# Ordering and PSUM placement in a four-layer conditional-residual kernel: routing matmuls against the shared MLP, layer-1 up/gate banks, and the expert weight ring

A Trainium2 kernel in raw Bass, reviewed for correctness before it was run.

## The reference

~~~python
import numpy as np
import jax
import jax.numpy as jnp
def _softmax(x, axis=-1):
    return jax.nn.softmax(x, axis=axis)
def _gelu(x):
    return jax.nn.gelu(x, approximate=True)
def _silu(x):
    return jax.nn.silu(x)
def _sigmoid(x):
    return jax.nn.sigmoid(x)
def _layernorm(x, axis=-1, eps=1e-05):
    m = jnp.mean(x, axis=axis, keepdims=True)
    v = jnp.var(x, axis=axis, keepdims=True)
    return (x - m) / jnp.sqrt(v + eps)
def _scatter_add(tgt, idx, src, axis=0):
    return tgt.at[idx].add(src)
def _segment_sum(src, seg, n):
    return jax.ops.segment_sum(src, seg, n)
kernel_name = 'mk_cond_resid_d4_seqx_r8_c0ff93'
def setup_inputs(seed: int=0):
    np.random.seed(seed)
    _w = jnp.asarray
    def _rec_inputs():
        import jax
        import jax.numpy as jnp
        _rk = jax.random.key(seed)
        x = 7.22e-05 + 1 * jax.random.normal(jax.random.fold_in(_rk, 1), (32, 32, 128), jnp.float32)
        _lenS = 32 - jax.random.randint(jax.random.fold_in(_rk, 7), (32,), 0, max(1, 32 // 4) + 1, jnp.int32)
        _lenS2 = 32 - jax.random.randint(jax.random.fold_in(_rk, 8), (32,), 0, max(1, 32 // 4) + 1, jnp.int32)
        cond_8 = -0.104238 + 1.01173 * jax.random.normal(jax.random.fold_in(_rk, 11), (32, 8), jnp.float32)
        return (x, cond_8)
    x, cond_8 = _rec_inputs()
    def _L0_cond_setup():
        import jax, jax.numpy as jnp
        import numpy as np
        TOP_K = 2
        NUM_MOE_LAYERS = 12
        def _gemma_mlp(x, gate_w, up_w, down_w):
            g = jnp.einsum('bsh,hi->bsi', x, gate_w)
            u = jnp.einsum('bsh,hi->bsi', x, up_w)
            return jnp.einsum('bsi,ih->bsh', jax.nn.gelu(g, approximate=True) * u, down_w)
        key = jax.random.key(seed)
        ks = jax.random.split(key, 8)
        B, S, H, I, E = (32, 32, 128, 512, 8)
        std = 0.02
        return {'x': jax.random.normal(ks[0], (B, S, H), jnp.float32), 'router_logits': jax.random.normal(ks[1], (B, E), jnp.float32), 'skill_gate': jax.random.normal(ks[2], (E, H, I), jnp.float32) * std, 'skill_up': jax.random.normal(ks[3], (E, H, I), jnp.float32) * std, 'skill_down': jax.random.normal(ks[4], (E, I, H), jnp.float32) * std, 'shared_gate': jax.random.normal(ks[5], (H, I), jnp.float32) * std, 'shared_up': jax.random.normal(ks[6], (H, I), jnp.float32) * std, 'shared_down': jax.random.normal(ks[7], (I, H), jnp.float32) * std}
    _L0_cond_all = _L0_cond_setup()
    _L0_cond_in = {k: v for k, v in _L0_cond_all.items() if k in ('skill_gate', 'skill_up', 'skill_down', 'shared_gate', 'shared_up', 'shared_down')}
    del _L0_cond_all
    def _L1_cond_setup():
        import jax, jax.numpy as jnp
        import numpy as np
        B, S, D = (16, 256, 128)
        E, H = (8, 256)
        key = jax.random.key(seed)
        ks = jax.random.split(key, 8)
        scale = 0.02
        x = jax.random.normal(ks[0], (B, S, D), dtype=jnp.float32)
        opcode_onehot = jax.random.uniform(ks[1], (B, E), dtype=jnp.float32)
        W_up = jax.random.normal(ks[2], (E, H, D), dtype=jnp.float32) * scale
        b_up = jnp.zeros((E, H), dtype=jnp.float32)
        W_gate = jax.random.normal(ks[3], (E, H, D), dtype=jnp.float32) * scale
        b_gate = jnp.zeros((E, H), dtype=jnp.float32)
        W_down = jax.random.normal(ks[4], (E, D, H), dtype=jnp.float32) * scale
        b_down = jnp.zeros((E, D), dtype=jnp.float32)
        return {'x': x, 'opcode_onehot': opcode_onehot, 'W_up': W_up, 'b_up': b_up, 'W_gate': W_gate, 'b_gate': b_gate, 'W_down': W_down, 'b_down': b_down}
    _L1_cond_all = _L1_cond_setup()
    _L1_cond_in = {k: v for k, v in _L1_cond_all.items() if k in ('W_up', 'b_up', 'W_gate', 'b_gate', 'W_down', 'b_down')}
    del _L1_cond_all
    def _L2_cond_setup():
        import jax, jax.numpy as jnp
        import numpy as np
        key = jax.random.key(seed)
        k1, k2, k3, k4, k5 = jax.random.split(key, 5)
        B, N, T, O, G = (32, 32, 128, 128, 8)
        x = jax.random.normal(k1, (B, N, T), dtype=jnp.float32)
        y = jax.random.uniform(k2, (B, G), dtype=jnp.float32)
        weight = jax.random.normal(k3, (G, O, T), dtype=jnp.float32) * (1.0 / np.sqrt(T))
        mask = jax.random.uniform(k4, (O, T), dtype=jnp.float32)
        bias = jax.random.normal(k5, (O,), dtype=jnp.float32)
        return {'x': x, 'y': y, 'weight': weight, 'mask': mask, 'bias': bias}
    _L2_cond_all = _L2_cond_setup()
    _L2_cond_in = {k: v for k, v in _L2_cond_all.items() if k in ('weight', 'mask', 'bias')}
    del _L2_cond_all
    def _L3_cond_setup():
        import jax, jax.numpy as jnp
        import numpy as np
        R = 16
        ALPHA = 32.0
        SCALING = ALPHA / R
        key = jax.random.key(seed)
        ks = jax.random.split(key, 6)
        B, T, C, O, E = (16, 1500, 128, 128, 8)
        x = jax.random.normal(ks[0], (B, T, C), dtype=jnp.float32)
        w = jax.random.uniform(ks[1], (B, E), dtype=jnp.float32)
        W_base = jax.random.normal(ks[2], (O, C), dtype=jnp.float32) * 0.02
        b_base = jax.random.normal(ks[3], (O,), dtype=jnp.float32) * 0.02
        As = jax.random.normal(ks[4], (E, R, C), dtype=jnp.float32) * 0.02
        Bs = jax.random.normal(ks[5], (E, O, R), dtype=jnp.float32) * 0.02
        return {'x': x, 'w': w, 'W_base': W_base, 'b_base': b_base, 'As': As, 'Bs': Bs}
    _L3_cond_all = _L3_cond_setup()
    _L3_cond_in = {k: v for k, v in _L3_cond_all.items() if k in ('W_base', 'b_base', 'As', 'Bs')}
    del _L3_cond_all
    return {'x': x, 'cond_8': cond_8, 'L0_cond_skill_gate': _L0_cond_in['skill_gate'], 'L0_cond_skill_up': _L0_cond_in['skill_up'], 'L0_cond_skill_down': _L0_cond_in['skill_down'], 'L0_cond_shared_gate': _L0_cond_in['shared_gate'], 'L0_cond_shared_up': _L0_cond_in['shared_up'], 'L0_cond_shared_down': _L0_cond_in['shared_down'], 'L1_cond_W_up': _L1_cond_in['W_up'], 'L1_cond_b_up': _L1_cond_in['b_up'], 'L1_cond_W_gate': _L1_cond_in['W_gate'], 'L1_cond_b_gate': _L1_cond_in['b_gate'], 'L1_cond_W_down': _L1_cond_in['W_down'], 'L1_cond_b_down': _L1_cond_in['b_down'], 'L2_cond_weight': _L2_cond_in['weight'], 'L2_cond_mask': _L2_cond_in['mask'], 'L2_cond_bias': _L2_cond_in['bias'], 'L3_cond_W_base': _L3_cond_in['W_base'], 'L3_cond_b_base': _L3_cond_in['b_base'], 'L3_cond_As': _L3_cond_in['As'], 'L3_cond_Bs': _L3_cond_in['Bs']}
def reference(x, cond_8, L0_cond_skill_gate, L0_cond_skill_up, L0_cond_skill_down, L0_cond_shared_gate, L0_cond_shared_up, L0_cond_shared_down, L1_cond_W_up, L1_cond_b_up, L1_cond_W_gate, L1_cond_b_gate, L1_cond_W_down, L1_cond_b_down, L2_cond_weight, L2_cond_mask, L2_cond_bias, L3_cond_W_base, L3_cond_b_base, L3_cond_As, L3_cond_Bs):
    import jax
    import jax.numpy as jnp
    def _L0_cond_ref(x, router_logits, skill_gate, skill_up, skill_down, shared_gate, shared_up, shared_down):
        import jax, jax.numpy as jnp
        import numpy as np
        TOP_K = 2
        NUM_MOE_LAYERS = 12
        def _gemma_mlp(x, gate_w, up_w, down_w):
            g = jnp.einsum('bsh,hi->bsi', x, gate_w)
            u = jnp.einsum('bsh,hi->bsi', x, up_w)
            return jnp.einsum('bsi,ih->bsh', jax.nn.gelu(g, approximate=True) * u, down_w)
        B = x.shape[0]
        E = skill_gate.shape[0]
        rw = jax.nn.softmax(router_logits.astype(jnp.float32), axis=-1)
        w, sel = jax.lax.top_k(rw, TOP_K)
        w = w / w.sum(axis=-1, keepdims=True)
        w = w.astype(x.dtype)
        scale = 1.0 / NUM_MOE_LAYERS
        w = scale * w + (1.0 - scale) * jax.lax.stop_gradient(w)
        dense_w = jnp.zeros((B, E), x.dtype).at[jnp.arange(B)[:, None], sel].add(w)
        def step(acc, params):
            g, u, d, we = params
            return (acc + we[:, None, None] * _gemma_mlp(x, g, u, d), None)
        out, _ = jax.lax.scan(step, jnp.zeros_like(x), (skill_gate, skill_up, skill_down, dense_w.T))
        out = out + _gemma_mlp(x, shared_gate, shared_up, shared_down)
        return out
    def _L1_cond_ref(x, opcode_onehot, W_up, b_up, W_gate, b_gate, W_down, b_down):
        import jax, jax.numpy as jnp
        import numpy as np
        B, S, D = (16, 256, 128)
        E, H = (8, 256)
        expert = jnp.argmax(opcode_onehot, axis=-1)
        wu, bu = (W_up[expert], b_up[expert])
        wg, bg = (W_gate[expert], b_gate[expert])
        wd, bd = (W_down[expert], b_down[expert])
        up = jnp.einsum('bsd,bhd->bsh', x, wu) + bu[:, None, :]
        gate = jnp.einsum('bsd,bhd->bsh', x, wg) + bg[:, None, :]
        hidden = jax.nn.silu(up) * gate
        out = jnp.einsum('bsh,bdh->bsd', hidden, wd) + bd[:, None, :]
        return out
    def _L2_cond_ref(x, y, weight, mask, bias):
        import jax, jax.numpy as jnp
        import numpy as np
        masked_w = weight * mask[None, :, :]
        w_bot = jnp.einsum('bg,got->bot', y, masked_w)
        return jnp.einsum('bnt,bot->bno', x, w_bot) + bias
    def _L3_cond_ref(x, w, W_base, b_base, As, Bs):
        import jax, jax.numpy as jnp
        import numpy as np
        R = 16
        ALPHA = 32.0
        SCALING = ALPHA / R
        out = jnp.einsum('btc,oc->bto', x, W_base) + b_base
        h = jnp.einsum('btc,erc->bter', x, As)
        lora = jnp.einsum('bter,eor,be->bto', h, Bs, w)
        return out + lora * SCALING
    x = x + _L0_cond_ref(x, cond_8, L0_cond_skill_gate, L0_cond_skill_up, L0_cond_skill_down, L0_cond_shared_gate, L0_cond_shared_up, L0_cond_shared_down)
    x = x + _L1_cond_ref(x, cond_8, L1_cond_W_up, L1_cond_b_up, L1_cond_W_gate, L1_cond_b_gate, L1_cond_W_down, L1_cond_b_down)
    x = x + _L2_cond_ref(x, cond_8, L2_cond_weight, L2_cond_mask, L2_cond_bias)
    x = x + _L3_cond_ref(x, cond_8, L3_cond_W_base, L3_cond_b_base, L3_cond_As, L3_cond_Bs)
    return x
_drawn_inputs = setup_inputs
def setup_inputs(seed=0):
    import zlib
    import numpy as np
    out = dict(_drawn_inputs(seed))
    spreads = {'L1_cond_b_up': (0.0, 0.8), 'L1_cond_b_gate': (0.0, 0.8), 'L1_cond_b_down': (0.0, 0.8)}
    factors = {'L0_cond_skill_gate': 7.196,
     'L0_cond_skill_up': 7.141,
     'L0_cond_skill_down': 7.162,
     'L0_cond_shared_gate': 5.395,
     'L0_cond_shared_up': 5.312,
     'L0_cond_shared_down': 5.3,
     'L1_cond_W_up': 7.103,
     'L1_cond_W_gate': 6.989,
     'L1_cond_W_down': 6.492,
     'L3_cond_b_base': 49.488,
     'L2_cond_bias': 8.0}
    for name, (base, spread) in spreads.items():
        noise = np.random.default_rng([zlib.crc32(name.encode()), seed]).standard_normal(out[name].shape)
        drawn = base * np.exp(spread * noise) if base else spread * noise
        out[name] = jnp.asarray(drawn.astype(out[name].dtype))
    for name, factor in factors.items():
        out[name] = (out[name] * factor).astype(out[name].dtype)
    return out
~~~

## The kernel before

This version deadlocked:

~~~text
DeadlockException: Deadlock detected!
simulate(): machine quiescent with 44 timeline(s) still parked — deadlock:
  core 0 I-1462: parked on DeviceAcquire { device: Engine { engine: PE, component: WAIT_STAGE }, role: OTHER, parts: DeviceParts { mask: 65535, mode: 0 } }
  core 0 I-1462: parked on SemWait { wait: SyncWait { sync_type: semaphore, id: 127, ant_name: Some("hidden_done"), wait_mode: sem_ge_imm, wait_value: Some(1), wait_reg: None }, receive_overhead_ns: 29 }
  core 0 I-1464: parked on DeviceAcquire { device: Engine { engine: PE, component: WAIT_STAGE }, role: OTHER, parts: DeviceParts { mask: 65535, mode: 0 } }
  core 0 I-1465: parked on DeviceAcquire { device: Engine { engine: PE, component: WAIT_STAGE }, role: OTHER, parts: DeviceParts { mask: 65535, mode: 0 } }
  core 0 I-1466: parked on DeviceAcquire { device: Engine { engine: PE, component: WAIT_STAGE }, role: OTHER, parts: DeviceParts { mask: 65535, mode: 0 } }
  core 0 I-1468: parked on DeviceAcquire { device: Engine { engine: PE, component: WAIT_STAGE }, role: OTHER, parts: DeviceParts { mask: 65535, mode: 0 } }
  core 0 I-1469: parked on DeviceAcquire { device: Engine { engine: PE, component: WAIT_STAGE }, role: OTHER, parts: DeviceParts { mask: 65535, mode: 0 } }
  core 0 I-1471: parked on DeviceAcquire { device: Engine { engine: PE, component: WAIT_STAGE }, role: OTHER, parts: DeviceParts { mask: 65535, mode: 0 } }
[cut]
~~~

~~~python
from contextlib import ExitStack
import concourse.bass as bass
from concourse import mybir
from concourse.alu_op_type import AluOpType as ALU
F32 = mybir.dt.float32
I32 = mybir.dt.int32
ACT = mybir.ActivationFunctionType
AX_X = mybir.AxisListType.X
P = 128
B, N, E = 32, 32, 8
TOK = B * N
I0, I1 = 512, 256
C0, C1 = I0 // P, I1 // P
TOP0, TOP1 = 2, 1
T = 4
TN = T * N
TILES0 = (TOP0 * B + E * (T - 1)) // T
TILES1 = (TOP1 * B + E * (T - 1)) // T
SLOTS0, SLOTS1 = T * TILES0, T * TILES1
SLOTS = SLOTS0 + SLOTS1
COLS = (B + T) * N
R = 16
GU0 = 2 * I0
W0 = GU0 + C0 * P
W1 = 2 * I1 + C1 * P + 8
UP1, GATE1, DOWN1, BUP1 = 0, I1, 2 * I1, 2 * I1 + C1 * P
BGATE1, BDOWN1 = BUP1 + C1, BUP1 + 2 * C1
RING1 = 4
W2 = E * P + P + 1
W3 = 3 * P + 1
HALF = TOK // 2
SH = 2 * C0
MIX = 1.0 / 12
SCALING = 2.0
XS = 4
K_TRI = 0
K_THR = K_TRI + E * E
K_TILE = K_THR + E
K_SLOT = K_TILE + TILES0
K_SPARE = K_SLOT + SLOTS0
K_UPPER = K_SPARE + SLOTS
K_ONES = K_UPPER + B
K_BCOL = K_ONES + P
K_ALL = K_BCOL + 1
def whole(first, end, step):
    assert (end - first) % step == 0
    return first, end - step + 1, step
def constants():
    import numpy as np
    c = np.zeros((B, K_ALL), np.float32)
    c[:, K_TRI:K_THR] = np.tril(np.ones((E, E)), -1).reshape(-1)
    c[:, K_THR:K_TILE] = T * np.arange(E)
    c[:, K_TILE:K_SLOT] = np.arange(TILES0)
    c[:, K_SLOT:K_SPARE] = 1 + np.arange(SLOTS0)
    c[:, K_SPARE:K_UPPER] = N * (B + np.arange(SLOTS) % T)
    c[:, K_UPPER:K_ONES] = np.triu(np.ones((B, B)), 1)
    c[:, K_ONES:K_BCOL] = 1.0
    c[:, K_BCOL] = N * np.arange(B)
    return c
def build(nc, consts, cond, condT, xT, shared, experts0, experts1, l2, l3, outT):
    with ExitStack() as ctx:
        def sb(name, shape, dt=F32):
            return ctx.enter_context(nc.sbuf_tensor(name, shape, dt))
        def sem(name):
            return ctx.enter_context(nc.semaphore(name))
        k = sb("k", [B, K_ALL])
        x0 = sb("x0", [P, COLS])
        x1 = sb("x1", [P, COLS])
        x2 = sb("x2", [P, COLS])
        x3 = sb("x3", [P, TOK])
        x4 = sb("x4", [P, TOK])
        wsh = sb("wsh", [P, W0])
        we0 = sb("we0", [P, E * W0])
        gu_st = [sb(f"gu_st{i}", [P, GU0]) for i in range(2)]
        dn_st = [sb(f"dn_st{i}", [P, C0 * P]) for i in range(2)]
        we1 = [sb(f"we1_{i}", [P, W1]) for i in range(RING1)]
        w2 = sb("w2", [P, W2])
        wm2 = sb("wm2", [P, E * P])
        w3 = sb("w3", [P, W3])
        y_bc = sb("y_bc", [P, E * B])
        y_er = sb("y_er", [P, B])
        xg = [sb(f"xg{i}", [P, TN]) for i in range(2)]
        act_o = [sb(f"act_o{i}", [P, HALF]) for i in range(2)]
        hid = [sb(f"hid{i}", [P, HALF]) for i in range(2)]
        xs = [sb(f"xs{i}", [P, HALF]) for i in range(XS)]
        hw = [sb(f"hw{i}", [P, HALF]) for i in range(2)]
        v = sb("v", [B, 2, E])
        mx = sb("mx", [B, 1])
        cm = sb("cm", [B, E])
        ex = sb("ex", [B, E])
        esum = sb("esum", [B, 1])
        erec = sb("erec", [B, 1])
        gt = sb("gt", [B, 2, E, E])
        eq = sb("eq", [B, 2, E, E])
        rank = sb("rank", [B, 2, E])
        chosen = sb("chosen", [B, 2, E])
        wm = sb("wm", [B, E])
        den = sb("den", [B, 1])
        drec = sb("drec", [B, 1])
        wn = sb("wn", [B, E])
        wpart = sb("wpart", [B, E])
        wsel = sb("wsel", [B, E])
        more = sb("more", [B, 2 * E, E])
        ntile = sb("ntile", [B, 2, E])
        before = sb("before", [B, 2, E, E])
        start = sb("start", [B, 2, E])
        pos = sb("pos", [B, 2, E])
        pos1 = sb("pos1", [B, 2, E])
        hit = sb("hit", [B, SLOTS, E])
        hitw = sb("hitw", [B, SLOTS0, E])
        at = sb("at", [B, SLOTS])
        atw = sb("atw", [B, SLOTS0])
        w_slot = sb("w_slot", [P, SLOTS0])
        empty = sb("empty", [1, SLOTS])
        spare = sb("spare", [1, SLOTS])
        slot_col = sb("slot_col", [1, SLOTS], I32)
        below = sb("below", [1, TILES0 + TILES1, E])
        ecount = sb("ecount", [1, TILES0 + TILES1])
        tile_col = sb("tile_col", [1, TILES0], I32)
        tile_e1 = sb("tile_e1", [1, TILES1], I32)
        bank = [ctx.enter_context(nc.psum_tensor(f"bank{i}", [P, 512], F32)) for i in range(8)]
        gate_ps = [bank[0], bank[2]]
        up_ps = [bank[1], bank[3]]
        y_ps = [bank[4], bank[5]]
        half_ps = [bank[6], bank[7]]
        route_ps = bank[5]
        R_PRE, R_CNT, R_IDX, R_OCC, R_W = 0, 16, 32, 32 + SLOTS, 32 + 2 * SLOTS
        k_in = sem("k_in")
        cond_in = sem("cond_in")
        y_in = sem("y_in")
        x_in = [sem(f"x_in{h}") for h in range(2)]
        sh_in = sem("sh_in")
        shd_in = sem("shd_in")
        we0_in = sem("we0_in")
        we1_in = [sem(f"we1_in{i}") for i in range(RING1)]
        w2_in = sem("w2_in")
        w3_in = sem("w3_in")
        out_done = sem("out_done")
        spare_set = sem("spare_set")
        dve_step = sem("dve_step")
        centred = sem("centred")
        exped = sem("exped")
        chosen_set = sem("chosen_set")
        counted = sem("counted")
        at_set = sem("at_set")
        slotted = sem("slotted")
        tables_set = sem("tables_set")
        gate_ready = sem("gate_ready")
        up_ready = sem("up_ready")
        act_done = sem("act_done")
        hidden_done = sem("hidden_done")
        y_ready = sem("y_ready")
        x1_set = sem("x1_set")
        gu_staged = sem("gu_staged")
        dn_staged = sem("dn_staged")
        gathered = sem("gathered")
        scattered = sem("scattered")
        up1_ready = sem("up1_ready")
        gate1_ready = sem("gate1_ready")
        act1_done = sem("act1_done")
        hidden1_done = sem("hidden1_done")
        y1_ready = sem("y1_ready")
        gathered1 = sem("gathered1")
        scattered1 = sem("scattered1")
        wm2_set = sem("wm2_set")
        xs_ready = sem("xs_ready")
        l2_step = sem("l2_step")
        l2_ready = sem("l2_ready")
        x3_ready = sem("x3_ready")
        low_ready = sem("low_ready")
        hw_ready = sem("hw_ready")
        l3_ready = sem("l3_ready")
        x4_ready = sem("x4_ready")
        def blocks(ap):
            return ap.rearrange("p (b n) -> p b n", n=N)
        def columns(eng, regs, table, first, highest):
            eng.load(regs, table[0:1, bass.ds(first, len(regs))])
            return [eng.snap(r, min_val=0, max_val=highest) for r in regs]
        block = ctx.enter_context(nc.Block())
        @block.sync
        def _(sp):
            sp.dma_start(x0[:, 0:HALF], xT[:, 0:HALF]).then_inc(x_in[0], 16)
            sp.dma_start(wsh[:, 0:GU0], shared[:, 0:GU0]).then_inc(sh_in, 16)
            sp.dma_start(wsh[:, GU0:W0], shared[:, GU0:W0]).then_inc(shd_in, 16)
            sp.dma_start(x0[:, HALF:TOK], xT[:, HALF:TOK]).then_inc(x_in[1], 16)
            for e in range(E):
                sp.dma_start(we0[:, e * W0:(e + 1) * W0], experts0[e]).then_inc(we0_in, 16)
            sp.dma_start(w2[:], l2).then_inc(w2_in, 16)
            sp.dma_start(w3[:], l3).then_inc(w3_in, 16)
            reg = sp.alloc_register("sp_expert")
            sp.wait_ge(tables_set, 1)
            def load1(t, slot):
                expert, = columns(sp, [reg], tile_e1, t, E - 1)
                sp.dma_start(we1[slot][:], experts1[bass.ds(expert, 1)].rearrange("a p w -> (a p) w")) \
                  .then_inc(we1_in[slot], 16)
            for t in range(RING1):
                load1(t, t)
            rounds = (TILES1 - RING1) // RING1
            with sp.Fori(*whole(RING1, RING1 * (1 + rounds), RING1)) as t0:
                for i in range(RING1):
                    sp.wait_ge(y1_ready, t0 + (i - RING1 + 1))
                    load1(t0 + i, i)
            for t in range(RING1 * (1 + rounds), TILES1):
                sp.wait_ge(y1_ready, t - RING1 + 1)
                load1(t, t % RING1)
            for h in range(2):
                sp.wait_ge(x4_ready, h + 1)
                sp.dma_start(outT[:, h * HALF:(h + 1) * HALF], x4[:, h * HALF:(h + 1) * HALF]).then_inc(out_done, 16)
            sp.wait_ge(out_done, 32)
        @block.gpsimd
        def _(pool):
            for x in (x0, x1):
                last = pool.memset(x[:, TOK:COLS], 0.0)
            last.then_inc(spare_set, 1)
            pool.wait_ge(spare_set, 1)
            pool.wait_ge(w2_in, 16)
            pool.tensor_tensor(wm2[:].rearrange("p (g o) -> p g o", g=E),
                               w2[:, 0:E * P].rearrange("p (g o) -> p g o", g=E),
                               w2[:, E * P:E * P + P].unsqueeze(1).broadcast_to([P, E, P]),
                               ALU.mult).then_inc(wm2_set, 1)
            regs = [pool.alloc_register(f"pool_slot{j}") for j in range(T)]
            for h in range(2):
                pool.wait_ge(x_in[h], 16)
            pool.wait_ge(tables_set, 1)
            def gather(x, t, first, buf, done):
                cols = columns(pool, regs, slot_col, first + t * T, COLS - N)
                for j, col in enumerate(cols):
                    last = pool.tensor_copy(buf[:, j * N:(j + 1) * N], x[:, bass.ds(col, N)])
                last.then_inc(done, 1)
            for t in range(2):
                gather(x0, t, 0, xg[t], gathered)
            with pool.Fori(*whole(2, TILES0, 2)) as t0:
                for i in range(2):
                    pool.wait_ge(up_ready, t0 + (i + SH - 1))
                    gather(x0, t0 + i, 0, xg[i], gathered)
            pool.wait_ge(scattered, TILES0)
            for t in range(2):
                gather(x1, t, SLOTS0, xg[t], gathered1)
            with pool.Fori(*whole(2, TILES1, 2)) as t0:
                for i in range(2):
                    pool.wait_ge(gate1_ready, t0 + (i - 1))
                    gather(x1, t0 + i, SLOTS0, xg[i], gathered1)
        @block.scalar
        def _(act):
            act.dma_start(v[:, 1, :], cond).then_inc(cond_in, 16)
            act.dma_start(k[:], consts).then_inc(k_in, 16)
            act.dma_start(y_bc[:], condT.rearrange("g b -> (g b)").unsqueeze(0).broadcast_to([P, E * B])) \
               .then_inc(y_in, 16)
            act.dma_start(y_er[:], condT.unsqueeze(1).broadcast_to([E, R, B])).then_inc(y_in, 16)
            act.wait_ge(centred, 1)
            act.activation(ex[:], cm[:], ACT.Exp, accum_out=esum[:]).then_inc(exped, 1)
            def gelu(q, i, free=True):
                act.wait_ge(gate_ready, q + 1)
                if free:
                    act.wait_ge(hidden_done, q - 1)
                act.activation(act_o[i][:], gate_ps[i][:], ACT.Gelu_apprx_tanh).then_inc(act_done, 1)
            reg = act.alloc_register("act_expert")
            def stage_down(t, i, free=True):
                if free:
                    act.wait_ge(y_ready, t + (SH - 1))
                col, = columns(act, [reg], tile_col, t, (E - 1) * W0)
                act.copy(dn_st[i][:], we0[:, bass.ds(col + GU0, C0 * P)]).then_inc(dn_staged, 1)
            for q in range(SH):
                gelu(q, q % 2, q >= 2)
            act.wait_ge(tables_set, 1)
            act.wait_ge(we0_in, 16 * E)
            stage_down(0, 0, False)
            gelu(SH, 0)
            stage_down(1, 1, False)
            with act.Fori(*whole(1, TILES0 - 1, 2)) as t0:
                for i in range(2):
                    gelu(t0 + (i + SH), (1 + i) % 2)
                    stage_down(t0 + (i + 1), i)
            gelu(SH + TILES0 - 1, 1)
            def silu(t, slot, i, free=True):
                act.wait_ge(up1_ready, t + 1)
                if free:
                    act.wait_ge(hidden1_done, t - 1)
                for c in range(C1):
                    last = act.activation(act_o[i][:, c * TN:(c + 1) * TN],
                                          gate_ps[i][:, c * TN:(c + 1) * TN], ACT.Silu,
                                          bias=we1[slot][:, BUP1 + c:BUP1 + c + 1])
                last.then_inc(act1_done, 1)
            for t in range(2):
                silu(t, t, t, False)
            with act.Fori(*whole(2, TILES1, RING1)) as t0:
                for i in range(RING1):
                    silu(t0 + i, (2 + i) % RING1, i % 2)
        @block.vector
        def _(dve):
            steps = [0]
            def then(ins):
                steps[0] += 1
                ins.then_inc(dve_step, 1)
                dve.wait_ge(dve_step, steps[0])
            tri = k[:, K_TRI:K_THR].rearrange("b (e f) -> b e f", e=E).unsqueeze(1).broadcast_to([B, 2, E, E])
            other = v[:].unsqueeze(2).broadcast_to([B, 2, E, E])
            own = v[:].unsqueeze(3).broadcast_to([B, 2, E, E])
            dve.wait_ge(cond_in, 16)
            then(dve.reduce_max(mx[:], v[:, 1, :], AX_X))
            dve.tensor_scalar(cm[:], v[:, 1, :], mx[:, 0:1], None, ALU.subtract).then_inc(centred, 1)
            dve.wait_ge(exped, 1)
            then(dve.reciprocal(erec[:], esum[:]))
            then(dve.tensor_scalar(v[:, 0, :], ex[:], erec[:, 0:1], None, ALU.mult))
            dve.wait_ge(k_in, 16)
            dve.tensor_tensor(gt[:], other, own, ALU.is_gt)
            then(dve.tensor_tensor(eq[:], other, own, ALU.is_equal))
            then(dve.tensor_tensor(eq[:], eq[:], tri, ALU.mult))
            then(dve.tensor_tensor(gt[:], gt[:], eq[:], ALU.add))
            then(dve.reduce_sum(rank[:], gt[:], AX_X))
            dve.tensor_scalar(chosen[:, 0, :], rank[:, 0, :], float(TOP0), None, ALU.is_lt)
            then(dve.tensor_scalar(chosen[:, 1, :], rank[:, 1, :], float(TOP1), None, ALU.is_lt))
            dve.tensor_tensor(wm[:], v[:, 0, :], chosen[:, 0, :], ALU.mult).then_inc(chosen_set, 1)
            dve.wait_ge(chosen_set, 1)
            then(dve.reduce_sum(den[:], wm[:], AX_X))
            then(dve.reciprocal(drec[:], den[:]))
            then(dve.tensor_scalar(wn[:], wm[:], drec[:, 0:1], None, ALU.mult))
            then(dve.tensor_scalar(wpart[:], wn[:], 1.0 - MIX, None, ALU.mult))
            dve.scalar_tensor_tensor(out=wsel[:], in0=wn[:], scalar=MIX, in1=wpart[:], op0=ALU.mult, op1=ALU.add)
            dve.wait_ge(counted, 1)
            then(dve.tensor_tensor(more[:],
                                   route_ps[0:B, R_CNT:R_CNT + 2 * E].unsqueeze(2).broadcast_to([B, 2 * E, E]),
                                   k[:, K_THR:K_TILE].unsqueeze(1).broadcast_to([B, 2 * E, E]), ALU.is_gt))
            then(dve.reduce_sum(ntile[:].rearrange("b l e -> b (l e)"), more[:], AX_X))
            then(dve.tensor_tensor(before[:], ntile[:].unsqueeze(2).broadcast_to([B, 2, E, E]), tri, ALU.mult))
            then(dve.reduce_sum(start[:], before[:], AX_X))
            then(dve.scalar_tensor_tensor(out=pos[:], in0=start[:], scalar=float(T),
                                          in1=route_ps[0:B, R_PRE:R_PRE + 2 * E].rearrange("b (l e) -> b l e", l=2),
                                          op0=ALU.mult, op1=ALU.add))
            then(dve.scalar_tensor_tensor(out=pos1[:], in0=pos[:], scalar=1.0, in1=chosen[:],
                                          op0=ALU.add, op1=ALU.mult))
            for layer, first, n in ((0, 0, SLOTS0), (1, SLOTS0, SLOTS1)):
                last = dve.tensor_tensor(hit[:, first:first + n, :],
                                         pos1[:, layer, :].unsqueeze(1).broadcast_to([B, n, E]),
                                         k[:, K_SLOT:K_SLOT + n].unsqueeze(2).broadcast_to([B, n, E]), ALU.is_equal)
            then(last)
            dve.reduce_sum(at[:], hit[:], AX_X)
            then(dve.tensor_tensor(hitw[:], hit[:, 0:SLOTS0, :], wsel[:].unsqueeze(1).broadcast_to([B, SLOTS0, E]),
                                   ALU.mult))
            dve.reduce_sum(atw[:], hitw[:], AX_X).then_inc(at_set, 1)
            for layer, first, n in ((0, 0, TILES0), (1, TILES0, TILES1)):
                last = dve.tensor_tensor(below[:, first:first + n, :],
                                         start[0:1, layer, :].unsqueeze(1).broadcast_to([1, n, E]),
                                         k[0:1, K_TILE:K_TILE + n].unsqueeze(2).broadcast_to([1, n, E]), ALU.is_le)
            then(last)
            then(dve.reduce_sum(ecount[:], below[:], AX_X))
            dve.tensor_scalar(tile_col[:], ecount[:, 0:TILES0], -1.0, float(W0), ALU.add, ALU.mult)
            dve.tensor_scalar(tile_e1[:], ecount[:, TILES0:], -1.0, None, ALU.add)
            dve.wait_ge(slotted, 1)
            dve.tensor_copy(w_slot[:], route_ps[:, R_W:R_W + SLOTS0])
            then(dve.tensor_scalar(empty[:], route_ps[0:1, R_OCC:R_OCC + SLOTS], -1.0, 1.0, ALU.mult, ALU.add))
            then(dve.tensor_tensor(spare[:], empty[:], k[0:1, K_SPARE:K_UPPER], ALU.mult))
            dve.tensor_tensor(slot_col[:], spare[:], route_ps[0:1, R_IDX:R_IDX + SLOTS], ALU.add) \
               .then_inc(tables_set, 1)
            def hidden(q, i, free=True):
                dve.wait_ge(act_done, q + 1)
                dve.wait_ge(up_ready, q + 1)
                if free:
                    dve.wait_ge(y_ready, q - 1)
                dve.tensor_tensor(hid[i][:], act_o[i][:], up_ps[i][:], ALU.mult).then_inc(hidden_done, 1)
            expert_reg = dve.alloc_register("dve_expert")
            slot_regs = [dve.alloc_register(f"dve_slot{j}") for j in range(T)]
            def stage_gu(t, i, free=True):
                if free:
                    dve.wait_ge(up_ready, t + (SH - 1))
                col, = columns(dve, [expert_reg], tile_col, t, (E - 1) * W0)
                dve.tensor_copy(gu_st[i][:], we0[:, bass.ds(col, GU0)]).then_inc(gu_staged, 1)
            def scatter(t, i, free=True):
                cols = columns(dve, slot_regs, slot_col, t * T, COLS - N)
                dve.wait_ge(y_ready, t + (SH + 1))
                if free:
                    dve.wait_ge(scattered, t)
                for j, col in enumerate(cols):
                    last = dve.scalar_tensor_tensor(
                        out=x1[:, bass.ds(col, N)], in0=y_ps[i][:, j * N:(j + 1) * N],
                        scalar=w_slot[:, bass.ds(t * T + j, 1)], in1=x1[:, bass.ds(col, N)],
                        op0=ALU.mult, op1=ALU.add)
                last.then_inc(scattered, 1)
            def shared_sum(h):
                dve.wait_ge(y_ready, C0 * (h + 1))
                cut = slice(h * HALF, (h + 1) * HALF)
                dve.tensor_tensor(x1[:, cut], x0[:, cut], half_ps[h][:], ALU.add).then_inc(x1_set, 1)
            for q in range(SH - 1):
                hidden(q, q % 2, q >= 2)
                if q == C0 + 1:
                    shared_sum(0)
            dve.wait_ge(we0_in, 16 * E)
            dve.wait_ge(tables_set, 1)
            stage_gu(0, 0, False)
            stage_gu(1, 1, False)
            hidden(SH - 1, 1)
            shared_sum(1)
            hidden(SH, 0)
            stage_gu(2, 0)
            hidden(SH + 1, 1)
            dve.wait_ge(x1_set, 2)
            dve.wait_ge(spare_set, 1)
            scatter(0, 0, False)
            stage_gu(3, 1)
            with dve.Fori(*whole(2, TILES0 - 2, 2)) as t0:
                for i in range(2):
                    hidden(t0 + (i + SH), i)
                    scatter(t0 + (i - 1), 1 - i)
                    stage_gu(t0 + (i + 2), i)
            for t in range(TILES0 - 2, TILES0):
                hidden(SH + t, t % 2)
                scatter(t - 1, (t - 1) % 2)
            scatter(TILES0 - 1, (TILES0 - 1) % 2)
            def hidden1(t, slot, i, free=True):
                dve.wait_ge(act1_done, t + 1)
                dve.wait_ge(gate1_ready, t + 1)
                if free:
                    dve.wait_ge(y1_ready, t - 1)
                for c in range(C1):
                    cut = slice(c * TN, (c + 1) * TN)
                    last = dve.scalar_tensor_tensor(
                        out=hid[i][:, cut], in0=gate_ps[i][:, GATE1 + c * TN:GATE1 + (c + 1) * TN],
                        scalar=we1[slot][:, BGATE1 + c:BGATE1 + c + 1], in1=act_o[i][:, cut],
                        op0=ALU.add, op1=ALU.mult)
                last.then_inc(hidden1_done, 1)
            def scatter1(t, slot, i):
                cols = columns(dve, slot_regs, slot_col, t * T + SLOTS0, COLS - N)
                dve.wait_ge(y1_ready, t + 1)
                for j, col in enumerate(cols):
                    last = dve.scalar_tensor_tensor(
                        out=x2[:, bass.ds(col, N)], in0=y_ps[i][:, j * N:(j + 1) * N],
                        scalar=we1[slot][:, BDOWN1:BDOWN1 + 1], in1=x1[:, bass.ds(col, N)],
                        op0=ALU.add, op1=ALU.add)
                last.then_inc(scattered1, 1)
            for t in range(2):
                hidden1(t, t, t, False)
            scatter1(0, 0, 0)
            with dve.Fori(*whole(2, TILES1, RING1)) as t0:
                for i in range(RING1):
                    hidden1(t0 + i, (2 + i) % RING1, i % 2)
                    dve.wait_ge(scattered1, t0 + (i - 1))
                    scatter1(t0 + (i - 1), (1 + i) % RING1, 1 - i % 2)
            dve.wait_ge(scattered1, TILES1 - 1)
            scatter1(TILES1 - 1, (TILES1 - 1) % RING1, 1)
            dve.wait_ge(y_in, 32)
            dve.wait_ge(scattered1, TILES1)
            for h in range(2):
                cut = slice(h * HALF, (h + 1) * HALF)
                for g in range(E):
                    n = h * E + g
                    if n >= XS:
                        dve.wait_ge(l2_step, n - XS + 1)
                    by = y_bc[:, g * B + h * B // 2:g * B + (h + 1) * B // 2]
                    dve.tensor_tensor(blocks(xs[n % XS][:]), blocks(x2[:, cut]),
                                      by.unsqueeze(2).broadcast_to([P, B // 2, N]), ALU.mult).then_inc(xs_ready, 1)
                if h == 0:
                    continue
                for g in range(2):
                    cut = slice(g * HALF, (g + 1) * HALF)
                    dve.wait_ge(l2_ready, g + 1)
                    if g == 0:
                        dve.wait_ge(w2_in, 16)
                    dve.scalar_tensor_tensor(out=x3[:, cut], in0=half_ps[g][:], scalar=w2[:, W2 - 1:W2],
                                             in1=x2[:, cut], op0=ALU.add, op1=ALU.add).then_inc(x3_ready, 1)
            dve.wait_ge(w3_in, 16)
            for h in range(2):
                dve.wait_ge(low_ready, h + 1)
                by = y_er[:, h * B // 2:(h + 1) * B // 2]
                dve.scalar_tensor_tensor(out=blocks(hw[h][:]), in0=blocks(up_ps[h][:]), scalar=SCALING,
                                         in1=by.unsqueeze(2).broadcast_to([P, B // 2, N]),
                                         op0=ALU.mult, op1=ALU.mult).then_inc(hw_ready, 1)
            dve.wait_ge(x3_ready, 2)
            for h in range(2):
                cut = slice(h * HALF, (h + 1) * HALF)
                dve.wait_ge(l3_ready, h + 1)
                dve.scalar_tensor_tensor(out=x4[:, cut], in0=gate_ps[h][:], scalar=w3[:, W3 - 1:W3],
                                         in1=x3[:, cut], op0=ALU.add, op1=ALU.add).then_inc(x4_ready, 1)
        @block.tensor
        def _(pe):
            pe.wait_ge(k_in, 16)
            pe.wait_ge(chosen_set, 1)
            flat = chosen[:].rearrange("b l e -> b (l e)")
            pe.matmul(route_ps[0:B, R_PRE:R_PRE + 2 * E], k[:, K_UPPER:K_ONES], flat, start=True, stop=True)
            pe.matmul(route_ps[0:B, R_CNT:R_CNT + 2 * E], k[:, K_ONES:K_ONES + B], flat, start=True, stop=True) \
              .then_inc(counted, 1)
            def shared_gu(q):
                h, c = divmod(q, C0)
                moving = x0[:, h * HALF:(h + 1) * HALF]
                if q >= 2:
                    pe.wait_ge(hidden_done, q - 1)
                pe.matmul(gate_ps[q % 2][:], wsh[:, c * P:(c + 1) * P], moving,
                          start=True, stop=True).then_inc(gate_ready, 1)
                pe.matmul(up_ps[q % 2][:], wsh[:, I0 + c * P:I0 + (c + 1) * P], moving,
                          start=True, stop=True).then_inc(up_ready, 1)
            def shared_down(q):
                h, c = divmod(q, C0)
                pe.wait_ge(hidden_done, q + 1)
                pe.matmul(half_ps[h][:], wsh[:, GU0 + c * P:GU0 + (c + 1) * P], hid[q % 2][:],
                          start=(c == 0), stop=(c == C0 - 1)).then_inc(y_ready, 1)
            def tile_gu(t, i):
                pe.wait_ge(gu_staged, t + 1)
                pe.wait_ge(gathered, t + 1)
                pe.wait_ge(hidden_done, t + (SH - 1))
                for ps, first, ready in ((gate_ps, 0, gate_ready), (up_ps, I0, up_ready)):
                    for c in range(C0):
                        last = pe.matmul(ps[i][:, c * TN:(c + 1) * TN],
                                         gu_st[i][:, first + c * P:first + (c + 1) * P], xg[i][:],
                                         start=True, stop=True)
                    last.then_inc(ready, 1)
            def tile_down(t, i, free=True):
                pe.wait_ge(dn_staged, t + 1)
                pe.wait_ge(hidden_done, t + (SH + 1))
                if free:
                    pe.wait_ge(scattered, t - 1)
                for c in range(C0):
                    last = pe.matmul(y_ps[i][:, 0:TN], dn_st[i][:, c * P:(c + 1) * P],
                                     hid[i][:, c * TN:(c + 1) * TN], start=(c == 0), stop=(c == C0 - 1))
                last.then_inc(y_ready, 1)
            pe.wait_ge(x_in[0], 16)
            pe.wait_ge(sh_in, 16)
            shared_gu(0)
            pe.wait_ge(shd_in, 16)
            for q in range(1, SH):
                if q == C0:
                    pe.wait_ge(x_in[1], 16)
                shared_gu(q)
                shared_down(q - 1)
                if q == 1:
                    pe.wait_ge(at_set, 1)
                    pe.matmul(route_ps[0:1, R_IDX:R_IDX + SLOTS], k[:, K_BCOL:K_BCOL + 1], at[:],
                              start=True, stop=True)
                    pe.matmul(route_ps[0:1, R_OCC:R_OCC + SLOTS], k[:, K_ONES:K_ONES + 1], at[:],
                              start=True, stop=True)
                    pe.matmul(route_ps[:, R_W:R_W + SLOTS0], k[:, K_ONES:K_ONES + P], atw[:],
                              start=True, stop=True).then_inc(slotted, 1)
            tile_gu(0, 0)
            shared_down(SH - 1)
            tile_gu(1, 1)
            tile_down(0, 0, False)
            with pe.Fori(*whole(1, TILES0 - 1, 2)) as t0:
                for i in range(2):
                    tile_gu(t0 + (i + 1), i)
                    tile_down(t0 + i, 1 - i)
            tile_down(TILES0 - 1, 1)
            def tile_ug1(t, slot, i, free=True):
                if free:
                    pe.wait_ge(hidden1_done, t - 1)
                pe.wait_ge(gathered1, t + 1)
                for first, ready in ((UP1, up1_ready), (GATE1, gate1_ready)):
                    for c in range(C1):
                        last = pe.matmul(gate_ps[i][:, first + c * TN:first + (c + 1) * TN],
                                         we1[slot][:, first + c * P:first + (c + 1) * P], xg[i][:],
                                         start=True, stop=True)
                    last.then_inc(ready, 1)
            def tile_down1(t, slot, i, free=True):
                pe.wait_ge(hidden1_done, t + 1)
                if free:
                    pe.wait_ge(scattered1, t - 1)
                for c in range(C1):
                    last = pe.matmul(y_ps[i][:, 0:TN], we1[slot][:, DOWN1 + c * P:DOWN1 + (c + 1) * P],
                                     hid[i][:, c * TN:(c + 1) * TN], start=(c == 0), stop=(c == C1 - 1))
                last.then_inc(y1_ready, 1)
            for t in range(2):
                pe.wait_ge(we1_in[t], 16)
                tile_ug1(t, t, t, False)
            tile_down1(0, 0, 0, False)
            rounds = (TILES1 - 2) // RING1
            with pe.Fori(*whole(1, 1 + rounds * RING1, RING1)) as t0:
                for i in range(RING1):
                    slot = (2 + i) % RING1
                    pe.wait_ge(we1_in[slot], (t0 + (i + 1 - slot)) * (16 // RING1) + 16)
                    tile_ug1(t0 + (i + 1), slot, i % 2)
                    tile_down1(t0 + i, (1 + i) % RING1, 1 - i % 2)
            tile_down1(TILES1 - 1, (TILES1 - 1) % RING1, 1)
            pe.wait_ge(wm2_set, 1)
            for h in range(2):
                for g in range(E):
                    n = h * E + g
                    pe.wait_ge(xs_ready, n + 1)
                    last = pe.matmul(half_ps[h][:], wm2[:, g * P:(g + 1) * P], xs[n % XS][:],
                                     start=(g == 0), stop=(g == E - 1)).then_inc(l2_step, 1)
                    if g == E - 1:
                        pe.wait_ge(l2_step, n + 1)
                        pe.sem_inc(l2_ready, 1)
            pe.wait_ge(w3_in, 16)
            for h in range(2):
                moving = x3[:, h * HALF:(h + 1) * HALF]
                pe.wait_ge(x3_ready, h + 1)
                pe.matmul(up_ps[h][:], w3[:, P:2 * P], moving, start=True, stop=True).then_inc(low_ready, 1)
                pe.matmul(gate_ps[h][:], w3[:, 0:P], moving, start=True, stop=False)
            for h in range(2):
                pe.wait_ge(hw_ready, h + 1)
                pe.matmul(gate_ps[h][:], w3[:, 2 * P:3 * P], hw[h][:], start=False, stop=True).then_inc(l3_ready, 1)
def kernel(x, cond_8, L0_cond_skill_gate, L0_cond_skill_up, L0_cond_skill_down, L0_cond_shared_gate,
           L0_cond_shared_up, L0_cond_shared_down, L1_cond_W_up, L1_cond_b_up, L1_cond_W_gate, L1_cond_b_gate,
           L1_cond_W_down, L1_cond_b_down, L2_cond_weight, L2_cond_mask, L2_cond_bias, L3_cond_W_base,
           L3_cond_b_base, L3_cond_As, L3_cond_Bs):
    import numpy as np
    import concourse.bacc as bacc
    from concourse.bass_utils import run_bass_kernel_spmd
    def chunked(w):
        w = np.asarray(w)
        c = w.reshape(*w.shape[:-2], -1, P, w.shape[-1])
        return np.swapaxes(c, -3, -2).reshape(*w.shape[:-2], P, -1)
    t = lambda a: np.swapaxes(np.asarray(a), -1, -2)
    col = lambda a: np.asarray(a)[..., None]
    arrays = {
        "consts": constants(),
        "cond": np.asarray(cond_8),
        "condT": t(cond_8),
        "xT": np.asarray(x).reshape(TOK, P).T,
        "shared": np.concatenate([np.asarray(L0_cond_shared_gate), np.asarray(L0_cond_shared_up),
                                  chunked(L0_cond_shared_down)], -1),
        "experts0": np.concatenate([np.asarray(L0_cond_skill_gate), np.asarray(L0_cond_skill_up),
                                    chunked(L0_cond_skill_down)], -1),
        "experts1": np.concatenate([t(L1_cond_W_up), t(L1_cond_W_gate), chunked(t(L1_cond_W_down)),
                                    chunked(col(L1_cond_b_up)), chunked(col(L1_cond_b_gate)),
                                    chunked(col(L1_cond_b_down)), np.zeros((E, P, 3), np.float32)], -1),
        "l2": np.concatenate([np.moveaxis(np.asarray(L2_cond_weight), -1, 0).reshape(P, E * P), t(L2_cond_mask),
                              col(L2_cond_bias)], -1),
        "l3": np.concatenate([t(L3_cond_W_base), np.asarray(L3_cond_As).reshape(E * R, P).T,
                              np.moveaxis(np.asarray(L3_cond_Bs), 1, -1).reshape(E * R, P),
                              col(L3_cond_b_base)], -1),
    }
    arrays = {name: np.ascontiguousarray(a) for name, a in arrays.items()}
    nc = bacc.Bacc("TRN2", target_bir_lowering=False, num_devices=1)
    aps = [nc.dram_tensor(name, a.shape, mybir.dt.from_np(a.dtype), kind="ExternalInput").ap()
           for name, a in arrays.items()]
    out = nc.dram_tensor("outT", (P, TOK), F32, kind="ExternalOutput").ap()
    build(nc, *aps, out)
    r = run_bass_kernel_spmd(nc, [arrays], core_ids=[0])
    return np.ascontiguousarray(r.results[0]["outT"].T).reshape(B, N, P)
~~~

## The change

The kernel runs four conditional residual layers over 1024 tokens in raw engine streams. It routes batch rows into tiles of four slots per expert, gathers them, runs the expert MLPs and scatters the results back. This revision issues the slot-table matmuls before the first shared down-projection, so the vector engine can finish the tables before it produces hidden activations. It also puts layer 1's up and gate products in separate PSUM banks, and it frees a weight-ring slot only after the scatter that reads that slot's down bias.

~~~diff
--- before.py
+++ after.py
@@ -197,12 +197,12 @@
                 load1(t, t)
             rounds = (TILES1 - RING1) // RING1
             with sp.Fori(*whole(RING1, RING1 * (1 + rounds), RING1)) as t0:
                 for i in range(RING1):
-                    sp.wait_ge(y1_ready, t0 + (i - RING1 + 1))
+                    sp.wait_ge(scattered1, t0 + (i - RING1 + 1))
                     load1(t0 + i, i)
             for t in range(RING1 * (1 + rounds), TILES1):
-                sp.wait_ge(y1_ready, t - RING1 + 1)
+                sp.wait_ge(scattered1, t - RING1 + 1)
                 load1(t, t % RING1)
             for h in range(2):
                 sp.wait_ge(x4_ready, h + 1)
                 sp.dma_start(outT[:, h * HALF:(h + 1) * HALF], x4[:, h * HALF:(h + 1) * HALF]).then_inc(out_done, 16)
@@ -413,9 +413,9 @@
                     dve.wait_ge(y1_ready, t - 1)
                 for c in range(C1):
                     cut = slice(c * TN, (c + 1) * TN)
                     last = dve.scalar_tensor_tensor(
-                        out=hid[i][:, cut], in0=gate_ps[i][:, GATE1 + c * TN:GATE1 + (c + 1) * TN],
+                        out=hid[i][:, cut], in0=up_ps[i][:, cut],
                         scalar=we1[slot][:, BGATE1 + c:BGATE1 + c + 1], in1=act_o[i][:, cut],
                         op0=ALU.add, op1=ALU.mult)
                 last.then_inc(hidden1_done, 1)
             def scatter1(t, slot, i):
@@ -518,17 +518,17 @@
             for q in range(1, SH):
                 if q == C0:
                     pe.wait_ge(x_in[1], 16)
                 shared_gu(q)
-                shared_down(q - 1)
                 if q == 1:
                     pe.wait_ge(at_set, 1)
                     pe.matmul(route_ps[0:1, R_IDX:R_IDX + SLOTS], k[:, K_BCOL:K_BCOL + 1], at[:],
                               start=True, stop=True)
                     pe.matmul(route_ps[0:1, R_OCC:R_OCC + SLOTS], k[:, K_ONES:K_ONES + 1], at[:],
                               start=True, stop=True)
                     pe.matmul(route_ps[:, R_W:R_W + SLOTS0], k[:, K_ONES:K_ONES + P], atw[:],
                               start=True, stop=True).then_inc(slotted, 1)
+                shared_down(q - 1)
             tile_gu(0, 0)
             shared_down(SH - 1)
             tile_gu(1, 1)
             tile_down(0, 0, False)
@@ -540,11 +540,11 @@
             def tile_ug1(t, slot, i, free=True):
                 if free:
                     pe.wait_ge(hidden1_done, t - 1)
                 pe.wait_ge(gathered1, t + 1)
-                for first, ready in ((UP1, up1_ready), (GATE1, gate1_ready)):
+                for ps, first, ready in ((gate_ps, UP1, up1_ready), (up_ps, GATE1, gate1_ready)):
                     for c in range(C1):
-                        last = pe.matmul(gate_ps[i][:, first + c * TN:first + (c + 1) * TN],
+                        last = pe.matmul(ps[i][:, c * TN:(c + 1) * TN],
                                          we1[slot][:, first + c * P:first + (c + 1) * P], xg[i][:],
                                          start=True, stop=True)
                     last.then_inc(ready, 1)
             def tile_down1(t, slot, i, free=True):
~~~

## The check

The check is the build for the chip, then a run in the instruction-level simulator with its race detector on. The run must end, and the outputs must be finite and agree with the reference within bounds. The ways it can end:

A. it passes
B. a data race: two accesses to the same memory (SBUF, PSUM or DRAM) that nothing orders, a PSUM bank conflict among them
C. a semaphore race: a wait that different increments can meet, or an increment or clear that is not ordered with a wait and can change what the wait sees
D. deadlock or hang: instructions wait on each other for ever, whether the build finds the cycle, the simulator stops, or the run times out
E. NaN or inf turns up in an output or on the way
F. wrong values: finite, but they differ from the reference by more than the check allows
G. a read of memory that was never written or still holds another tile's data, or an access out of bounds
H. the build refuses the kernel: no space, an operand or instruction that the hardware rules do not allow, or a check of the builder such as low-precision accumulation
I. the chip stops the program with an error

## The review, before the run

**Start-up order.** The old stall was PE waiting for `hidden_done >= 1` in `shared_down(0)` while DVE sat at `dve.wait_ge(slotted, 1)`. PE now runs `shared_gu(0)`, `shared_gu(1)`, `wait_ge(at_set, 1)`, the three route matmuls, then `shared_down(0)`. Of PE, `at_set` needs only `counted`, which PE issued at its head, so that cycle is gone.

Further on, PE's `tile_gu(0)` needs `hidden_done >= 7`. DVE runs `hidden(0..6)` and `stage_gu(0)` and `stage_gu(1)` before `hidden(7)`. `shared_sum(1)` needs `y_ready >= 8`, and `shared_down(7)` follows `tile_gu(0)`, whose inputs are ready. No cycle.

**Layer 0 steady state (22 tiles).**
- PE loops t0=1..19, with `tile_gu` 2..21 and `tile_down` 1..20, then 21.
- DVE loops 2..19, then 20 and 21. `scattered` reaches 22, which Pool awaits.
- ACT's gelu index reaches 29.
- Reuse distance is two everywhere. `stage_gu(t)` waits `up_ready >= t+7`, which is `tile_gu(t-2)`. `stage_down(t)` waits `y_ready >= t+7`. `tile_down(t)` waits `scattered >= t-1`.

**Bank 5 shared by `route_ps` and `y_ps[1]`.** The first `y_ps[1]` write is `tile_down(1)`, behind `hidden_done >= 10`. DVE increments that after its last `route_ps` read. The slot matmuls follow `at_set`, after DVE read the prefix and count columns.

**Layer 1 banks.** Up goes to `gate_ps[i]` (banks 0 and 2) and gate to `up_ps[i]` (banks 1 and 3). ACT's Silu can read bank 0 while PE writes bank 1. The Trainium skill's page "PSUM — Partial Sum Buffer" says two engines on one bank and quadrant collide even at different columns, so the split matters. `hidden1` reads `up_ps[i][:, cut]`, matching the new matmul target. `tile_ug1(t)` waits `hidden1_done >= t-1`, which frees both banks. Tiles 0 and 1 are covered by `gathered1`, behind `scattered >= 22`.

**Weight ring.** `load1(t)` waits `scattered1 >= t-3`, so `scatter1(t-4)` has finished. It is the last reader of that slot, through `BDOWN1`, after the PE, Silu and `BGATE1` reads. Loads are 0..3, then 4..11, then 12 and 13. PE's wait for tile 12 is `(9+3)*4+16 = 64`, the fourth load of slot 0. For tile 2 it is 16, and for tile 5 it is 32. Only one DMA per slot semaphore is in flight. Progress holds: tile t+1 needs `scatter1(t-3)`, which does not depend on it.

**Same-engine hazards.** The Trainium skill's page "VectorE: DVE Perf Modes" warns that program order does not make a read-after-write safe. `scatter` waits `scattered >= t`. `scatter1` is preceded by a wait on the previous one, which matters for shared spare columns. Within a tile, spare columns differ by `slot % T`. `x2` is read after `scattered1 >= 14`, and `x3` after `x3_ready >= 2`.

**Layers 2 and 3.** `xs[n%4]` reuse waits `l2_step >= n-3`. `l2_ready` follows PE's own wait on `l2_step`. The open L3 groups sit in banks 0 and 2, separate from the low-rank outputs in 1 and 3.

**Indices and initialisation.** The largest column is 32*35 = 1120 = `COLS - N`. `slot_col` is read to 88+52+4 = 144. The R_W columns end at 408 of 512. Spare columns of `x0` and `x1` are zeroed and ordered by `spare_set`. TOP1 = 1 fills every real column of `x2`.

**Numerics and layout.** W1 = 512+256+2+2+1+3 = 776, with biases at 768, 770 and 772. Chunked down weights match the contraction. Routing counts are small exact integers, and everything but the `I32` index tables is fp32.

**Least trusted place.** The layer-1 ring and its hand-off from layer 0 rest on transitive ordering through `scattered`, `gathered1` and `scattered1`. Each link was found in code.

A 0.82, B 0.06, C 0.02, D 0.03, E 0.01, F 0.03, G 0.01, H 0.01, I 0.01

Forecast: A

## The result

The version passed the check.

## Why

**The start-up order is what the shown failure decides.** In the earlier version, PE's code order was `shared_gu(0)`, `shared_gu(1)`, `shared_down(0)`, then the three slot matmuls ending in `.then_inc(slotted, 1)`. DVE's code order was `dve.wait_ge(slotted, 1)` first, then `hidden(0)`, which makes the first `hidden_done` increment.

PE therefore stopped in `shared_down(0)` on `pe.wait_ge(hidden_done, q + 1)`, which is 1, ahead of the matmuls DVE needed. The tool output shows that wait parked: `hidden_done`, `wait_value: Some(1)`. DVE's side of the cycle is not in the lines shown and follows from the code.

Now `shared_down(q - 1)` comes after the slot matmuls. Those wait only for `at_set`. DVE reaches `at_set` through `counted`, which PE issues at its head, and `exped`, which ACT issues before any Gelu. Moving the slot block to a trip with q of 2 or more would restore the cycle, because `shared_gu(2)` also waits for `hidden_done >= 1` (not run).

**Layer-1 PSUM banks.** Up goes to `gate_ps[i]` and gate to `up_ps[i]`, so ACT reads bank 0 or 2 while PE writes bank 1 or 3. As the review notes, two engines on one bank and quadrant collide even at disjoint columns. The old code put both halves in `gate_ps[i]`, and `up1_ready` let ACT start while PE could still be writing gate columns.

Reuse is held by `pe.wait_ge(hidden1_done, t - 1)`: DVE's read of `up_ps[i]` ends there, and Silu's read of `gate_ps[i]` ended before it. The first two tiles are held by `gathered1`, which follows `pool.wait_ge(scattered, TILES0)`. The later low-rank writes to `up_ps` come after PE's own wait for `hidden1_done >= 14` in `tile_down1(13)`.

Had `hidden1` kept reading `gate_ps` at columns 256 to 511, it would have read finite layer-0 leftovers and given wrong values (not run).

**Weight ring.** `scatter1` reads `we1[slot][:, BDOWN1:BDOWN1 + 1]` after its wait on `y1_ready`. The old reload waited on that same semaphore, so a reload of all 776 columns and the bias read were unordered. `sp.wait_ge(scattered1, t0 + (i - RING1 + 1))` places the reload of tile t after `scatter1(t-4)`, the last reader.

The threshold also leaves room to progress. `load1(4)` needs `scatter1(0)`, hence `tile_down1(0)`, which PE issues before its loop. A threshold of t would deadlock (not run). In PE's order, `tile_ug1(4)` comes before `tile_down1(3)`. The first waits for `load1(4)`, which would wait for `scatter1(3)`, which needs the second.

PE's load waits count correctly: tile 4 needs 32 on slot 0, and tile 12 needs 64.

**Bank 5 shared by `route_ps` and `y_ps[1]`.** `tile_down(1)` is the first `y_ps[1]` write and waits for `hidden_done >= 10`. DVE's last read of `route_ps` comes before its first `hidden`.

**Read-modify-write of `x1`.** `scatter` waits for `scattered >= t`, and spare columns inside one tile differ by `slot % T`, so consecutive tiles cannot lose an update.

**What the evidence does not settle.** The earlier run stopped in layer 0, so it never reached the old layer-1 banks or the old ring wait. That those two would have been reported is argued from code, not from a run. The pass shows the edits together; no run leaves out just one of them.

## On a chip

The layer-0 ranking compares softmax values built from the Exp table, and the Trainium skill's page "ScalarE: Activation LUTs" measures exp errors up to 165 ULP, so a near-tie could select a different expert on a chip. How close these inputs come to such a tie, and whether the simulator's Exp matches the table bit for bit, is not shown.

## The review in hindsight

The forecast was right. The deciding step was placing PE's sequence `shared_gu(0)`, `shared_gu(1)`, `wait_ge(at_set, 1)`, route matmuls, `shared_down(0)` beside DVE's `dve.wait_ge(slotted, 1)`, and then following `at_set` back to `counted` at the head of PE's stream.

It also found the last reader of a ring slot, the `BDOWN1` read in `scatter1`, and checked that PE's load counts still fit: 16, 32 and 64 for tiles 2, 5 and 12.

One hand-off touched by the change was left without its own line. `up_ps` is now read by layer 1 as well, before layer 3 writes its low-rank products there. The review says only that the L3 groups sit in separate banks. The ordering exists, through `hidden1_done >= 14` in `tile_down1(13)`, so the conclusion stands.

## What to carry to other kernels

When a deadlock is repaired by moving work in one engine's stream, list that engine's waits and increments in code order beside the partner's, and follow each wait back to an increment that needs nothing later. A run that stopped early says nothing about code it never reached, so buffers and banks past the stall need checking by hand. Free a ring slot on the semaphore of its last reader, including small operands such as a bias column; check that every other reader finishes before that one, and that the threshold does not wait for a tile that itself needs the load. Give products that different engines touch at the same time separate PSUM banks, since disjoint columns of one bank still collide in the same quadrant.
